# A change to a kernel

A Trainium2 kernel in raw Bass. Each change is traced through the code before it is run; then its result is given, and at the end why.

## The inputs

From the reference program:

~~~python
kernel_name = 'mk_gnn_preln_d2_gnn_r64_64d637'
~~~

The reference program's inputs, by name, type and shape:

~~~text
x: float32 [100000, 64]
src: int32 [50000]
dst: int32 [50000]
edge_attr_32: float32 [50000, 32]
edge_weight: float32 [50000]
L0_gnn_W_neigh: float32 [64, 64]
L0_gnn_b_neigh: float32 [64]
L0_gnn_W_self: float32 [64, 64]
L1_gnn_u: float32 [16, 1]
L1_gnn_W1: float32 [97, 128]
L1_gnn_b1: float32 [128]
L1_gnn_W2: float32 [128, 64]
L1_gnn_b2: float32 [64]
~~~

## The kernel

This version passes the check below. Parts that the changes do not touch are left out, as marked.

~~~python
import math
from contextlib import ExitStack
import concourse.bass as bass
from concourse import mybir
F32 = mybir.dt.float32
BF16 = mybir.dt.bfloat16
F16 = mybir.dt.float16
I32 = mybir.dt.int32
U32 = mybir.dt.uint32
ALU = mybir.AluOpType
ACT = mybir.ActivationFunctionType
AX = mybir.AxisListType.X
P = 128
GT = 8
DIGIT = 32
FLT_MAX = 3.4028234663852886e38
EPS = 1e-5
class Own:
    def __init__(self, sem, paced):
        self.sem, self.paced, self.done, self.n, self.at, self.per = sem, paced, 0, 0, None, 0
# ... lines 21 to 34 left out
    def skip(self):
        self.n += 1
        self.eng.sem_inc(self.sem, 1)
    def note(self, ins):
        self.n += 1
        ins.then_inc(self.sem, 1)
        value = self.done + self.n
        return value if self.at is None else self.at * self.per + value
    def __call__(self, ins):
        value = self.note(ins)
        self.eng.wait_ge(self.sem, value)
        if self.paced is not None and not isinstance(value, int):
            self.eng.sem_inc(self.paced, 1)
def graph_layers(nc, x, src, dst, attr, weight, w_neigh, b_neigh, w_self, u, w1, b1, w2, b2, out):
    N, D = x.shape
    E, DE = attr.shape
    HID = w1.shape[1]
    KU = 3 * DE
    FT = E // P
    TAIL = E - FT * P
    NW = -(-N // P)
    LASTN = N - (NW - 1) * P
    NG = 2 * (-(-(FT + 1) // (2 * GT)))
    NT = NG * GT
    FG = FT // GT
# ... lines 60 to 66 stand in the diff
    WF = (N // P) // GT
    WR = N // P - WF * GT
    MEAN = -(-E * P // N)
    CH = min(P, -(-(MEAN + 4 * math.isqrt(MEAN)) // 32) * 32)
    SL = CH
    HALF = GT // 2
    SB = max(n for n in range(GT, P + 1, GT) if NWP % n == 0)
    NB = NWP // SB
# ... lines 75 to 77 left out
    with ctx:
        def sb(name, shape, dt=F32):
            return ctx.enter_context(nc.sbuf_tensor(name, shape, dt))
        def sem(name):
            return ctx.enter_context(nc.semaphore(name))
        def dram(name, shape, dt=F32):
            return nc.dram_tensor(name, shape, dt, kind="Internal").ap()
        ROWS = E + P + 48
        by_win = dram("by_win", [SL * NWP + P * NT, RE])
        message = dram("message", [2 * ROWS, RM])
# ... lines 88 to 95 left out
        before = sb("before", [P, DIGIT])
        iota_d = sb("iota_d", [P, DIGIT], BF16)
        iota_n = sb("iota_n", [P, P])
        row_n = sb("row_n", [P, 1])
        trash = sb("trash", [P, NT])
        first_of = sb("first_of", [P, NW + GT])
# ... lines 102 to 120 left out
        c0b = sb("c0b", [P, D])
# ... lines 122 to 124 left out
        ew = sb("ew", [P, NT])
        src_f = sb("src_f", [P, NT])
        dst_f = sb("dst_f", [P, NT])
# ... lines 128 to 164 left out
        RX = 8
# ... lines 166 to 168 left out
        rest = sb("rest", [P, GT, D])
# ... lines 170 to 173 left out
        hT = [sb(f"hT{b}", [P, 4, P]) for b in range(2)]
        m_row = [sb(f"m_row{b}", [P, GT, RM]) for b in range(2)]
        idx_st = sb("idx_st", [P, GT], U32)
        fill = sb("fill", [ROWS - E >> 1, 2, RM])
# ... lines 178 to 181 left out
        arena = sb("arena", [P, 2 * SB * RE])
        kb = [arena[0:SL, b * SB * RE:(b + 1) * SB * RE].rearrange("p (w c) -> p w c", w=SB) for b in range(2)]
        left = [sb(f"left{b}", [SB, SL]) for b in range(2)]
# ... lines 185 to 195 left out
        ps = [ctx.enter_context(nc.psum_tensor(f"ps{n}", [P, 512], F32)) for n in range(8)]
        paced = {e: sem(f"paced_{e}") for e in ("sp", "pool", "act", "dve", "pe")}
        owns = {e: Own(sem(f"own_{e}"), paced[e] if e in ("pool", "act") else None) for e in ("pool", "act", "dve", "pe")}
# ... lines 199 to 211 left out
        def ranking(name):
            return {s: sem(f"{name}_{s}") for s in (
# ... lines 214 to 220 left out
        def one_hots(g, b, name):
            grid = iota_d[:, :].unsqueeze(1).to_broadcast([P, GT, DIGIT])
            hi = hi_b[name][:, bass.ds(g * GT, GT)].unsqueeze(2).to_broadcast([P, GT, DIGIT])
            lo = lo_b[name][:, bass.ds(g * GT, GT)].unsqueeze(2).to_broadcast([P, GT, DIGIT])
            nc.vector.tensor_tensor(oh_hi[b][:, :, :], grid, hi, ALU.is_equal)
            return nc.vector.tensor_tensor(oh_lo[b][:, :, :], grid, lo, ALU.is_equal)
        def ranked_tiles(g, b, name):
            nc.vector.tensor_copy(code_s[b][:, :], code_h[name][:, bass.ds(g * GT, GT)])
            return one_hots(g, b, name)
        def rank_dve(dve, own, r, name, index):
# ... lines 231 to 233 left out
            with dve.Fori(0, TRIPS) as i:
                own.loop(i, 2 * (7 if name == "dst" else 9))
                for b in range(2):
                    g = i * 2 + b
                    dve.wait_ge(r["eq"], g + 1)
                    for half in range(2):
                        last = nc.vector.tensor_tensor(
                            same[b][:, 4 * half:4 * half + 4, :], ps[2 * b + half][:, :].rearrange("p (k c) -> p k c", c=P),
                            code_h[name][:, bass.ds(g * GT + 4 * half, 4)].unsqueeze(2).to_broadcast([P, 4, P]), ALU.is_equal)
                    last.then_inc(r["same"], 1)
# ... lines 244 to 249 left out
                    dve.wait_ge(own.sem, scanned)
                    own(nc.vector.tensor_copy(begin_p[b][:, 0, :, :], begin[b][:, :, :]))
                    nc.vector.tensor_tensor(begin_p[b][:, 1, :, :], begin[b][:, :, :], begin_p[b][:, 0, :, :],
                                            ALU.subtract).then_inc(r["begin"], 1)
# ... lines 254 to 257 left out
                    if name == "dst":
                        own(nc.vector.tensor_scalar(index[:, bass.ds(g * GT, GT)], pos_f[:, :], float(ROWS), None, ALU.add))
                    else:
                        nc.vector.tensor_scalar(beyond_f[:, :], pos_f[:, :], float(SL), float(1 << 23), ALU.is_ge, ALU.mult)
                        own(nc.vector.scalar_tensor_tensor(pos_g[:, :], pos_f[:, :], float(NWP),
                                                           code_h[name][:, bass.ds(g * GT, GT)], ALU.mult, ALU.add))
                        own(nc.vector.tensor_tensor(pos_g[:, :], pos_g[:, :], beyond_f[:, :], ALU.add))
                        own(nc.vector.scalar_tensor_tensor(index[:, bass.ds(g * GT, GT)], pos_g[:, :], 0.0,
                                                           trash[:, bass.ds(g * GT, GT)], ALU.max, ALU.min))
# ... lines 267 to 269 left out
        def rank_pe(pe, r):
            with pe.Fori(0, TRIPS) as i:
                for b in range(2):
# ... lines 273 to 275 left out
                    for half in range(2):
                        bank = ps[2 * b + half]
                        nc.tensor.matmul(bank[:, :].rearrange("p (k c) -> p k c", c=P), identh[:, :],
                                         later[:, :].unsqueeze(1).to_broadcast([P, 4, P]), start=True, stop=False)
                        for k in range(4):
                            last = nc.tensor.matmul(
                                bank[:, P * k:P * k + P],
                                code_s[b][:, 4 * half + k:4 * half + k + 1].to_broadcast([P, P]),
                                identh[:, :], start=False, stop=(k == 3))
                    last.then_inc(r["eq"], 1)
                    pe.wait_ge(r["h_used"], g + 1)
                    for k in range(GT):
                        last = nc.tensor.matmul(h_ps[:, k, :], oh_hi[b][:, k, :], oh_lo[b][:, k, :],
                                                start=True, stop=True)
                    last.then_inc(r["h"], 1)
                    pe.wait_ge(r["t_used"], g + 1)
                    for k in range(GT):
                        last = nc.tensor.matmul(ps[4 + k // 4][0:DIGIT, P * (k % 4):P * (k % 4) + P],
                                                oh_hi[b][:, k, :], identb[:, :], start=True, stop=True)
                    last.then_inc(r["t"], 1)
# ... lines 296 to 300 left out
                    for k in range(GT):
                        for part in range(2):
                            last = nc.tensor.matmul(g_ps[:, k, :], ohT[b][:, k, :], begin_p[b][:, part, :, k],
                                                    start=(part == 0), stop=(part == 1))
                    last.then_inc(r["look"], 1)
        def rank_act(act, own, r):
# ... lines 307 to 310 left out
            def step(g, b, count):
# ... lines 312 to 316 left out
                own(nc.scalar.activation(hist[b][:, :, 1:GT + 1], h_ps.rearrange("p k l -> p l k"), ACT.Copy))
# ... lines 318 to 321 left out
                nc.scalar.activation(ohT[b][:, 0:4, :], ps[4][0:DIGIT, :].rearrange("p (k c) -> p k c", c=P), ACT.Copy)
                own(nc.scalar.activation(ohT[b][:, 4:8, :], ps[5][0:DIGIT, :].rearrange("p (k c) -> p k c", c=P), ACT.Copy))
# ... lines 324 to 333 left out
        ln = {s: sem(f"ln_{s}") for s in ("centred", "squared", "summed", "root")}
        def wide(a):
            return a.unsqueeze(2).to_broadcast([P, GT, D])
        def norm_centre(own, b, x):
            own(nc.vector.tensor_reduce(stat[b][:, 0, :], x[:, :, :], AX, ALU.add))
            own(nc.vector.tensor_scalar(stat[b][:, 1, :], stat[b][:, 0, :], 1.0 / D, None, ALU.mult))
            nc.vector.tensor_tensor(xc[b][:, :, :], x[:, :, :], wide(stat[b][:, 1, :]),
                                    ALU.subtract).then_inc(ln["centred"], 1)
# ... lines 342 to 344 left out
        def norm_scale(dve, own, b, count, scale):
            dve.wait_ge(ln["root"], count)
            own(nc.vector.reciprocal(stat[b][:, 2, :], stat[b][:, 3, :]))
            if scale is not None:
                own(nc.vector.tensor_tensor(stat[b][:, 2, :], stat[b][:, 2, :], scale, ALU.mult))
            return nc.vector.scalar_tensor_tensor(h[b][:, :, :], xc[b][:, :, :], 0.0, wide(stat[b][:, 2, :]),
                                                  ALU.max, ALU.mult)
        def norm_square(act, b, count):
            act.wait_ge(ln["centred"], count)
            nc.scalar.activation(sq[:, :, :], xc[b][:, :, :], ACT.Square).then_inc(ln["squared"], 1)
        def norm_root(act, b, count):
            act.wait_ge(ln["summed"], count)
            nc.scalar.activation(stat[b][:, 3, :], stat[b][:, 3, :], ACT.Sqrt, bias=eps_t[:, :],
                                 scale=1.0 / D).then_inc(ln["root"], 1)
        def transpose_h(pe, bank, b, done):
            for k in range(4):
# ... lines 361 to 366 stand in the diff
        made = {n: sem(f"made_{n}") for n in ("const", "pads", "wsT_ps", "wsT", "c0_ps", "hbias", "c0", "srcs", "rows",
                                              "counts", "starts", "messages", "zeros")}
        starts_out, counts_out = sem("starts_out"), sem("counts_out")
        filled, zeroed = sem("filled"), sem("zeroed")
        win_sent = sem("win_sent")
# ... lines 372 to 378 stand in the diff
        order_out = [sem(f"sort_out{b}") for b in range(2)]
        again_in, again_out, again_own = sem("again_in"), sem("again_out"), sem("again_own")
        message_pt = message[0:FT * P, :].rearrange("(p t) c -> p t c", p=P)
        win_rows = by_win[0:SL * NWP, :].rearrange("(s w) c -> s w c", w=NWP)
        EARLY = RX
        assert EARLY < MG
        def edge_load(eng, tile, source, what):
            eng.dma_start(tile[:, 0:FT], source[0:FT * P].rearrange("(p t) -> p t", p=P)).then_inc(loaded[what], 16)
# ... lines 387 to 390 left out
        with nc.Block() as block:
            @block.sync
            def _(sp):
# ... lines 394 to 402 left out
                edge_load(sp, ew, weight, "edges")
# ... lines 404 to 416 left out
                sp.dma_start(u0[:, :], u[0:1, :].to_broadcast([P, 1])).then_inc(loaded["weights"], 16)
                sp.dma_start(w2_sb[:, :], w2).then_inc(loaded["weights"], 16)
                sp.dma_start(b2b[:, :], b2.unsqueeze(0).to_broadcast([P, D])).then_inc(loaded["weights"], 16)
                sp.dma_start(bnb[:, :], b_neigh.unsqueeze(0).to_broadcast([P, D])).then_inc(loaded["weights"], 16)
                for table in (message[E:ROWS, :], message[ROWS + E:2 * ROWS, :]):
                    sp.dma_start(table.rearrange("(p a) c -> p a c", a=2), fill[:, :, :]).then_inc(filled, 16)
                sp.wait_ge(made["counts"], 1)
                sp.dma_start(starts_d[1, :].rearrange("(p l) -> p l", p=DIGIT), start_i["win"][:, :]).then_inc(counts_out, 16)
                sp.wait_ge(counts_out, 16)
                for n in range(NB):
                    sp.dma_start(win_n[:, n:n + 1],
# ... lines 428 to 434 stand in the diff
                        sp.dma_start(message_pt[:, FG * GT:FT, :], m_row[g % 2][:, 0:RT, :]).then_inc(msg_out[g % 2], 16)
                        sp.dma_start(message[FT * P:E, :], m_row[g % 2][0:TAIL, RT, :]).then_inc(msg_out[g % 2], 16)
                def take(n):
                    if n >= 2:
                        sp.wait_ge(srt["k_ps"], n - 1)
                    sp.dma_start(kb[n % 2][:, :, :], win_rows[:, n * SB:n * SB + SB, :]).then_inc(key_in[n % 2], 16)
                for g in range(EARLY):
# ... lines 442 to 451 left out
                for g in range(EARLY, MG):
# ... lines 453 to 456 left out
                sp.dma_start(starts[:, :, :], starts_d.unsqueeze(0)).then_inc(loaded["starts"], 16)
                for b in range(2):
                    sp.wait_ge(msg_out[b], 16 * (len(range(b, MG, 2)) + (b == FG % 2)))
# ... lines 460 to 465 left out
            def _(pool):
                own = own_waits(pool, "pool")
                nc.gpsimd.memset(src_i[:, :], -1)
                nc.gpsimd.memset(dst_i[:, :], -1)
                nc.gpsimd.memset(code_i[:, :], -1)
                nc.gpsimd.memset(next_i[:, :], N)
                nc.gpsimd.memset(ew[:, :], 0.0)
                nc.gpsimd.memset(wn2[:, :], 0.0)
# ... lines 474 to 480 stand in the diff
                    if full:
                        own(nc.gpsimd.affine_select(out=t[:, :], in_=t[:, :], compare_op=ALU.is_ge, fill=0.0,
                                                    base=0, pattern=[[-1, P]], channel_multiplier=1))
                    else:
                        own(nc.gpsimd.affine_select(out=t[:, :], in_=t[:, :], compare_op=ALU.not_equal, fill=1.0,
                                                    base=0, pattern=[[-1, P]], channel_multiplier=1))
                own(nc.gpsimd.memset(before[:, :], 1.0))
                own(nc.gpsimd.affine_select(out=before[:, :], in_=before[:, :], compare_op=ALU.is_gt, fill=0.0,
                                            base=0, pattern=[[1, DIGIT]], channel_multiplier=-1))
                for t, pattern, base, lane in ((iota_d, [[1, DIGIT]], 0, 0), (iota_n, [[1, P]], 0, 0),
                                               (first_of, [[P, NW + GT]], 0, 0), (row_n, [[0, 1]], 0, 1),
# ... lines 492 to 500 left out
                def gather(g):
                    if g >= RX:
                        pool.wait_ge(ln["centred"], g - RX + 1)
                    for t in range(g * GT, min(g * GT + GT, FT + 1)):
                        nc.gpsimd.indirect_dma_start(
                            out=xg[g % RX][:, t % GT, :], out_offset=None, in_=x,
                            in_offset=bass.IndirectOffsetOnAxis(ap=idx_src[:, t:t + 1], axis=0)).then_inc(x_here[g % RX], 16)
                def scatter(t):
                    parts = P if t < FT else TAIL
                    nc.gpsimd.indirect_dma_start(
                        out=by_win, out_offset=bass.IndirectOffsetOnAxis(ap=idx_win[0:parts, t:t + 1], axis=0),
                        in_=rows[0:parts, t, :], in_offset=None).then_inc(win_sent, 16)
                pool.wait_ge(made["srcs"], 1)
                for g in range(EARLY):
# ... lines 515 to 522 left out
                for g in range(EARLY, MG):
# ... lines 524 to 526 left out
                with pool.If(pool.value_load(unsorted_i[0:1, 0:1], min_val=0, max_val=1) > 0):
                    pool.wait_ge(r_dst["idx"], NG)
                    pool.wait_ge(made["messages"], 1)
                    def resend(g, n_in, count, parts):
# ... lines 531 to 533 left out
                        for k, part in enumerate(parts):
                            nc.gpsimd.indirect_dma_start(
                                out=message, out_offset=bass.IndirectOffsetOnAxis(ap=idx_st[0:part, k:k + 1], axis=0),
                                in_=m_row[0][0:part, k, :], in_offset=None).then_inc(again_out, 16)
                        pool.wait_ge(again_out, count)
                    for g in range(FG):
                        nc.gpsimd.dma_start(m_row[0][:, :, :], message_pt[:, g * GT:g * GT + GT, :]).then_inc(again_in, 16)
                        resend(g, (g + 1) * 16, (g + 1) * (16 * GT), [P] * GT)
                    nc.gpsimd.dma_start(m_row[0][:, 0:RT, :], message_pt[:, FG * GT:FT, :]).then_inc(again_in, 16)
                    nc.gpsimd.dma_start(m_row[0][0:TAIL, RT, :], message[FT * P:E, :]).then_inc(again_in, 16)
# ... lines 544 to 547 left out
            def _(dve):
# ... lines 549 to 575 left out
                own(nc.vector.tensor_copy(dst_f[:, :], dst_i[:, 0:NT]))
# ... lines 577 to 580 left out
                own(nc.vector.tensor_copy(hrelu_b[:, :], hrelu[:, :].to_broadcast([P, P])))
# ... lines 582 to 586 left out
                own(nc.vector.tensor_copy(c0b[:, :], ps[1][:, 0:D]))
                own(nc.vector.tensor_tensor(biasb[:, :], b2b[:, :], bnb[:, :], ALU.add))
                own(nc.vector.tensor_tensor(biasb[:, :], biasb[:, :], c0b[:, :], ALU.add))
                dve.sem_inc(made["c0"], 1)
                def message_of(g):
                    b, r = g % 2, g % RX
                    n = min(GT, FT + 1 - g * GT)
                    before_it = g // RX * 16 * GT
                    dve.wait_ge(x_here[r], before_it + 16 * n)
                    norm_centre(own, b, xg[r])
# ... lines 597 to 606 stand in the diff
                    dve.wait_ge(srt["k_ps"], n + 1)
                    own(nc.vector.scalar_tensor_tensor(left[0][:, :], k_ps[b], float(P), iota_n[0:SB, 0:SL], ALU.mult, ALU.add))
                    dve.sem_inc(srt["taken"], 1)
                    for r in range(SL // 8):
                        eight = order[:, 8 * r:8 * r + 8]
                        own(nc.vector.max(eight, left[r % 2][:, :]))
                        if r < SL // 8 - 1:
                            own(nc.vector.match_replace(left[1 - r % 2][:, :], eight, left[r % 2][:, :], -1.0))
# ... lines 615 to 628 left out
                        dve.wait_ge(srt["e_ps"], n)
                    own(nc.vector.tensor_tensor(last_k[:, 0:SL - 1], key_s[:, 0:SL - 1], key_s[:, 1:SL], ALU.not_equal))
                    own(nc.vector.tensor_tensor(last_k[:, 0:SL - 1], last_k[:, 0:SL - 1], key_s[:, 0:SL - 1], ALU.mult))
                    own(nc.vector.tensor_copy(last_k[:, SL - 1:SL], key_s[:, SL - 1:SL]))
                    own(nc.vector.tensor_scalar(last_k[:, :], last_k[:, :], win_ok[:, n:n + 1], -1.0, ALU.mult, ALU.add))
                    dve.sem_inc(srt["end"], 1)
                    dve.wait_ge(srt["e_ps"], n + 1)
                    own(nc.vector.tensor_copy(end_n[:, n * SB:n * SB + SB], z_ps))
                    dve.sem_inc(srt["kept"], 1)
                for g in range(EARLY):
                    message_of(g)
                dve.wait_ge(loaded["counts"], 16 * NB)
                own(nc.vector.tensor_scalar(win_ok[:, :], win_n[:, :], float(SL), None, ALU.is_le))
                for n in range(NB):
# ... lines 643 to 648 stand in the diff
                dve.sem_inc(hg["rows"], 1)
                dve.wait_ge(hg["base"], 1)
                own(nc.vector.tensor_scalar(unsorted_f[:, :], ps[4][0:DIGIT, 0:1], 1.0, None, ALU.min))
                own(nc.vector.tensor_copy(row_base[:, :], ps[6][0:DIGIT, 0:1]))
                own(nc.vector.tensor_scalar(table_off[:, :], unsorted_f[:, :], float(ROWS), None, ALU.mult))
                own(nc.vector.tensor_copy(unsorted_i[:, :], unsorted_f[0:1, :]))
                own(nc.vector.tensor_tensor_scan(inclusive[:, :], ones[0:DIGIT, 0:DIGIT], total[:, :],
                                                 row_base[:, :], ALU.mult, ALU.add))
                own(nc.vector.tensor_tensor(start0["dst"][:, :], inclusive[:, :], total[:, :], ALU.subtract))
# ... lines 658 to 664 left out
                with dve.Else():
                    dve.sem_inc(own.sem, own.done - before_if)
            @block.tensor
            def _(pe):
# ... lines 669 to 680 left out
                def message_of(g):
                    b = g % 2
                    pe.wait_ge(hg["oh"], g + 1)
                    for k in range(GT):
                        last = nc.tensor.matmul(ps[5][0:DIGIT, 0:DIGIT], oh_hi[b][:, k, :], oh_lo[b][:, k, :],
                                                start=(g == 0 and k == 0), stop=(g == MG - 1 and k == GT - 1))
                    last.then_inc(hg["used"], 1)
                    pe.wait_ge(msg["h"], g + 1)
                    transpose_h(pe, 3 * b, b, msg["hT_ps"])
                    pe.wait_ge(msg["hT"], g + 1)
                    if g >= 2:
                        pe.wait_ge(msg["row"], g - 1)
                    for k in range(4):
                        last = nc.tensor.matmul(ps[1 + b][:, P * k:P * k + P], hT[b][:, k, :], wn2[:, :],
                                                start=True, stop=True)
                    last.then_inc(msg["m_ps"], 1)
# ... lines 697 to 702 left out
                for g in range(EARLY):
# ... lines 704 to 712 left out
                for g in range(EARLY, MG):
# ... lines 714 to 720 left out
                pe.wait_ge(msg["row"], MG)
# ... lines 722 to 726 left out
            def _(act):
# ... lines 728 to 730 left out
                for n in range(ZC):
                    act.dma_start(zeros_d[n], zeros[:, :]).then_inc(zeroed, 16)
                rank_act(act, own, r_win)
                nc.scalar.activation(root_eps[:, :], eps_t[:, :], ACT.Sqrt)
                def message_of(g):
                    b = g % 2
                    norm_square(act, b, g + 1)
# ... lines 738 to 748 stand in the diff
                own.fold()
                done = own.done
                with act.If(act.value_load(unsorted_i[0:1, 0:1], min_val=0, max_val=1) > 0):
                    rank_act(act, own, r_dst)
                    own.fold()
                with act.Else():
                    act.sem_inc(own.sem, own.done - done)
        RING = 4
        AHEAD = 2
        flat = rows[:, :, :].rearrange("p t c -> p (t c)")
        def in_rows(at, k, c):
            return flat[:, at:at + k * c].rearrange("p (k c) -> p k c", k=k)
        XW, CW, AW, FW = GT * D, GT * RM, GT * RE, 2 * 3 * SL
# ... lines 762 to 767 stand in the diff
        assert 2 * RING * XW + RING * (CW + AW + FW) <= NT * RE
        taken = [0]
        def part_of(tile, parts, *shape):
            size = math.prod(shape)
            at = taken[0]
            taken[0] += size
            piece = tile[0:parts, at:at + size]
            if len(shape) == 1:
                return piece
            return piece.rearrange("p (k c) -> p k c", k=shape[0])
        perm = part_of(arena, SL, GT * SL)
# ... lines 779 to 786 stand in the diff
        s_in = [s_all[:, b * GT * SL:(b + 1) * GT * SL] for b in range(RING)]
        assert RING * GT * SL <= 2 * ZW
        o_bank, hT_bank, pp_bank, z_bank, v_bank = (0, 1), 2, 3, (4, 5, 6, 7), 2
        w = {n: sem(f"win_{n}") for n in ("x_short", "biased", "perm", "pp", "u", "z", "hid", "v_ps", "v", "sel", "pick",
                                          "picked", "h", "hT_ps", "hT", "o_ps", "y")}
        x_loaded = [sem(f"win_x_loaded{b}") for b in range(RING)]
        ch_loaded = [sem(f"win_ch_loaded{b}") for b in range(RING)]
        a_loaded = [sem(f"win_a_loaded{b}") for b in range(RING)]
        stored = [sem(f"win_stored{b}") for b in range(RING)]
        cn0 = MG
# ... lines 797 to 800 left out
        def nth(g):
            return g // RING + 1
        with nc.Block() as block:
            @block.sync
            def _(sp):
                at = [sp.alloc_register(f"at{k}") for k in range(GT)]
                for g in range(WG):
                    b = g % RING
                    sp.reg_load(at, starts[0:1, 0, g * GT:g * GT + GT])
                    if g >= RING:
                        sp.wait_ge(ln["centred"], cn0 + g - RING + 1)
                        sp.wait_ge(w["biased"], g - RING + 1)
# ... lines 813 to 819 left out
                    if g >= RING:
                        sp.wait_ge(w["picked"], g - RING + 1)
                    for k in range(GT):
                        sp.dma_start(chunk[b][0:CH, k, :], message[bass.ds(sp.snap(at[k]), CH), :]).then_inc(ch_loaded[b], 16)
            @block.gpsimd
            def _(pool):
                def load(g):
                    b = g % RING
                    if g >= RING:
                        pool.wait_ge(w["pp"], g - RING + 1)
                        pool.wait_ge(w["u"], g - RING + 1)
                    pool.dma_start(a_in[b][0:SL, :, :], win_rows[:, g * GT:g * GT + GT, :]).then_inc(a_loaded[b], 16)
                    pool.dma_start(s_in[b][:, :], slot_d[g * GT:g * GT + GT, :].rearrange("w s -> (w s)").unsqueeze(0)
                                   .to_broadcast([SL, GT * SL])).then_inc(a_loaded[b], 16)
                    for q in range(4):
                        two = flag_d[:, g * GT + 2 * q:g * GT + 2 * q + 2, :].rearrange("f w s -> f (w s)")
                        pool.dma_start(f_in[b][DE * q:DE * q + DE, :, :],
                                       two.unsqueeze(0).to_broadcast([DE, 3, 2 * SL])).then_inc(a_loaded[b], 16)
                for g in range(AHEAD):
                    load(g)
                for g in range(WG):
                    b = g % RING
# ... lines 842 to 844 left out
                    if g >= RING:
                        pool.wait_ge(stored[b], (nth(g) - 1) * 16)
                    nc.gpsimd.tensor_tensor(y[b][:, :, :], x_in[b][:, :, :], biasb[:, :].unsqueeze(1).to_broadcast([P, GT, D]),
                                            ALU.add).then_inc(w["biased"], 1)
            @block.vector
            def _(dve):
                own = own_waits(dve, "dve")
                def permute(g):
                    dve.wait_ge(a_loaded[g % RING], nth(g) * (16 * 6))
                    if g >= 1:
                        dve.wait_ge(w["pp"], g)
                    nc.vector.tensor_scalar(perm[:, :], s_in[g % RING][:, :], row_n[0:SL, 0:1], None,
                                            ALU.is_equal).then_inc(w["perm"], 1)
                def scans(g):
                    f = f_in[g % RING]
# ... lines 860 to 865 left out
                    dve.wait_ge(own.sem, summed)
                    nc.vector.tensor_tensor(means[:, :], sums[:, :], f[:, 2, :], ALU.mult).then_inc(w["u"], 1)
                    dve.wait_ge(own.sem, topped)
                def select(g):
                    if g >= 2:
                        dve.wait_ge(w["o_ps"], g - 1)
                    nc.vector.tensor_tensor(sel[g % 2][:, :, :], iota_n[0:SL, :].unsqueeze(1).to_broadcast([SL, GT, P]),
                                            end_n[:, g * GT:g * GT + GT].unsqueeze(2).to_broadcast([SL, GT, P]),
                                            ALU.is_equal).then_inc(w["sel"], 1)
                def picks(g):
                    b, c = g % RING, g % 2
                    n = min(GT, NW + GT - g * GT)
# ... lines 878 to 884 stand in the diff
                                            ALU.is_equal).then_inc(w["pick"], 1)
                def centre(g):
                    dve.wait_ge(x_loaded[g % RING], nth(g) * 16)
                    norm_centre(own, g % 2, x_in[g % RING])
                def finish(g):
                    b = g % RING
                    dve.wait_ge(w["o_ps"], g + 1)
                    dve.wait_ge(w["biased"], g + 1)
                    nc.vector.tensor_tensor(y[b][:, :, :], y[b][:, :, :],
                                            ps[o_bank[g % 2]][:, :].rearrange("p (k c) -> p k c", c=D),
                                            ALU.add).then_inc(w["y"], 1)
                def values(g):
# ... lines 897 to 905 stand in the diff
                norm_scale(dve, own, 0, cn0 + 1, None).then_inc(w["h"], 1)
                for g in range(WG):
                    scans(g)
                    if g + 1 < WG:
                        permute(g + 1)
                    select(g)
                    picks(g)
                    if g + 1 < WG:
# ... lines 914 to 919 left out
                    if g + 1 < WG:
                        norm_scale(dve, own, (g + 1) % 2, cn0 + g + 2, None).then_inc(w["h"], 1)
                finish(WG - 1)
            @block.tensor
            def _(pe):
                def permute(g):
                    b = g % RING
# ... lines 927 to 929 left out
                    for s in range(2):
                        for q in range(4):
                            k = 2 * q + s
                            last = nc.tensor.matmul(ps[pp_bank][DE * q:DE * q + DE, SL * s:SL * s + SL], a_in[b][0:SL, k, 0:DE],
                                                    perm[:, SL * k:SL * k + SL], start=True, stop=True,
                                                    tile_position=(0, DE * q))
                    last.then_inc(w["pp"], 1)
                def hidden(g):
# ... lines 938 to 940 left out
                    for j, part in enumerate((sums, tops, means)):
                        for q in range(4):
                            last = nc.tensor.matmul(
                                ps[z_bank[q]][:, 0:2 * SL],
                                w1r[DE * q:DE * q + DE, j, :],
                                part[DE * q:DE * q + DE, :],
                                start=(j == 0), stop=(j == 2), tile_position=(DE * q, 0))
                    last.then_inc(w["z"], 1)
                def outer(g):
                    pe.wait_ge(w["hid"], g + 1)
                    if g >= 1:
                        pe.wait_ge(w["v"], g)
                    for k in range(GT):
                        last = nc.tensor.matmul(ps[v_bank][0:SL, D * k:D * k + D], hid[:, SL * k:SL * k + SL], w2_sb[:, :],
                                                start=True, stop=True)
                    last.then_inc(w["v_ps"], 1)
                def neighbours(g):
# ... lines 958 to 973 stand in the diff
                    if g >= 1:
                        pe.wait_ge(w["hT"], g)
                    transpose_h(pe, hT_bank, g % 2, w["hT_ps"])
                def selves(g):
                    pe.wait_ge(w["hT"], g + 1)
                    if g >= 2:
                        pe.wait_ge(w["y"], g - 1)
                    for k in range(4):
                        nc.tensor.matmul(ps[o_bank[g % 2]][:, P * k:P * k + P], hT[g % 2][:, k, :], wsT2[:, :],
# ... lines 983 to 997 left out
            def _(act):
                def store(g):
                    b = g % RING
# ... lines 1001 to 1007 left out
                def relu(g):
# ... lines 1009 to 1011 left out
                    for q in range(4):
                        last = nc.scalar.activation(hid[:, 2 * SL * q:2 * SL * q + 2 * SL], ps[z_bank[q]][:, 0:2 * SL],
                                                    ACT.Relu, bias=hbias[:, :])
                    last.then_inc(w["hid"], 1)
# ... lines 1016 to 1018 left out
                def turned(g):
                    act.wait_ge(w["hT_ps"], g + 1)
                    evacuate_hT(hT_bank, g % 2, w["hT"])
# ... lines 1022 to 1032 left out
                for b in range(RING):
                    act.wait_ge(stored[b], 16 * (len(range(b, WG, RING)) + (b == (WG - 1) % RING)))
        more = {n: sem(f"more_{n}") for n in ("longest", "in", "near", "pick", "ps", "y", "out")}
        over = {n: sem(f"over_{n}") for n in ("in", "row", "out", "dve", "pe")}
        taken[0] = 0
        far = part_of(xg_all, P, RM)
        far_o = part_of(xg_all, P, D)
        far_a = part_of(xg_all, P, RE)
        far_near = part_of(xg_all, P, 1)
        far_pick = part_of(xg_all, P, P)
        far_pen = part_of(xg_all, P, P)
        far_all = part_of(xg_all, P, 4, P)
        far_top = part_of(xg_all, P, 4)
        acc = part_of(xg_all, P, RE)
        tops_n = part_of(xg_all, P, DE)
        u_n = part_of(xg_all, P, KU)
        uT_n = part_of(xg_all, KU, P)
        hid_n = part_of(xg_all, P, P)
        one_n = part_of(xg_all, P, 3)
        v_n = part_of(xg_all, P, D)
# ... lines 1053 to 1055 left out
        with nc.Block() as block:
            def beyond(eng, body, tile, close):
                eng.wait_ge(more["longest"], 1)
                with eng.If(eng.value_load(longest[0:1, 0:1], min_val=0, max_val=E) > CH):
# ... lines 1060 to 1064 left out
            def named(eng, what):
                return eng.alloc_register(f"{what}_{eng.engine}".replace(".", "_"))
            def each_beyond(eng, body):
                n_done = named(eng, "further")
                eng.reg_mov(n_done, 0)
                for lo, hi, size in ((0, NW - 1, P), (NW - 1, NW, LASTN)):
                    with eng.Fori(lo, hi) as v:
                        first = eng.value_load(starts[0:1, 0, bass.ds(v, 1)], min_val=0, max_val=ROWS + E)
                        behind = eng.value_load(starts[0:1, 0, bass.ds(v + 1, 1)], min_val=0, max_val=ROWS + E)
                        with eng.If(behind - first > CH):
                            with eng.Fori(first + CH, behind, CH) as at:
# ... lines 1076 to 1079 left out
            def each_window(eng, tile, close):
# ... lines 1081 to 1085 left out
                for lo, hi, size in ((0, NW - 1, P), (NW - 1, NW, LASTN)):
                    with eng.Fori(lo, hi) as v:
                        count = eng.value_load(starts[0:1, 1, bass.ds(v, 1)], min_val=0, max_val=E)
                        with eng.If(count > SL):
                            def one(t, last):
                                eng.reg_add(t_done, t_done, 1)
                                tile(t, last, v, eng.snap(t_done), eng.snap(w_done), eng.snap(d_done), eng.snap(p_done))
# ... lines 1093 to 1105 left out
            def _(sp):
                def body(at, v, size, count):
                    sp.dma_start(far[0:CH, :], message[bass.ds(at, CH), :]).then_inc(more["in"], 16)
                    sp.dma_start(far_o[0:size, :], out[bass.ds(v * P, size), :]).then_inc(more["in"], 16)
                    sp.wait_ge(more["y"], count)
                    sp.sem_inc(paced["sp"], 1)
                    sp.dma_start(out[bass.ds(v * P, size), :], far_o[0:size, :]).then_inc(more["out"], 16)
                    sp.wait_ge(more["out"], count * 16)
                    sp.sem_inc(paced["sp"], 1)
                def tile(t, last, v, tiles, wins, d, p):
                    sp.wait_ge(over["pe"], p)
                    sp.sem_inc(paced["sp"], 1)
                    if last:
                        sp.dma_start(far_a[0:TAIL, 0:DE], attr[FT * P:E, :]).then_inc(over["in"], 16)
                    else:
                        sp.dma_start(far_a[:, 0:DE], attr_pt[:, bass.ds(t, 1), :].rearrange("p o c -> p (o c)")).then_inc(over["in"], 16)
                def close(v, size, tiles, wins, d, p):
                    sp.dma_start(far_o[0:size, :], out[bass.ds(v * P, size), :]).then_inc(over["row"], 16)
                    sp.wait_ge(over["dve"], d + 11)
                    sp.sem_inc(paced["sp"], 1)
                    sp.dma_start(out[bass.ds(v * P, size), :], far_o[0:size, :]).then_inc(over["out"], 16)
                    sp.wait_ge(over["out"], wins * 16)
                    sp.sem_inc(paced["sp"], 1)
                beyond(sp, body, tile, close)
            @block.vector
            def _(dve):
# ... lines 1132 to 1141 stand in the diff
                def tile(t, last, v, tiles, wins, d, p):
                    dve.wait_ge(over["in"], tiles * 16)
                    nc.vector.tensor_tensor(far_near[:, :], src_f[:, t:t + 1] if last else src_f[:, bass.ds(t, 1)],
                                            first_of[:, bass.ds(v, 1)], ALU.subtract).then_inc(over["dve"], 1)
                    dve.wait_ge(over["dve"], d + 1)
                    nc.vector.tensor_scalar(far_pick[:, :], iota_n[:, :], far_near[:, 0:1], None,
                                            ALU.is_equal).then_inc(over["dve"], 1)
                    dve.wait_ge(over["pe"], p + 1)
# ... lines 1150 to 1153 left out
                    for r in range(8):
                        dve.wait_ge(over["pe"], p + (3 + r))
                        nc.vector.tensor_tensor(far_all[:, :, :], ps[3][:, :].rearrange("p (c e) -> p c e", e=P),
                                                far_pen[:, :].unsqueeze(1).to_broadcast([P, 4, P]), ALU.add).then_inc(over["dve"], 1)
# ... lines 1158 to 1163 left out
                def close(v, size, tiles, wins, d, p):
# ... lines 1165 to 1178 left out
                    nc.vector.tensor_tensor(v_n[:, :], ps[3][:, 0:D], c0b[:, :], ALU.subtract).then_inc(over["dve"], 1)
# ... lines 1180 to 1182 left out
                    dve.wait_ge(over["row"], wins * 16)
# ... lines 1184 to 1190 left out
                dve.wait_ge(over["dve"], 2)
                own(nc.vector.tensor_tensor(counts[:, 0, :], starts[:, 0, 1:NW + 1], starts[:, 0, 0:NW], ALU.subtract))
                own(nc.vector.tensor_copy(counts[:, 1, :], starts[:, 1, 0:NW]))
                own(nc.vector.tensor_reduce(longest[:, :], counts[:, :, :].rearrange("p n l -> p (n l)"), AX, ALU.max))
                dve.sem_inc(more["longest"], 1)
                beyond(dve, body, tile, close)
            @block.tensor
# ... lines 1198 to 1204 stand in the diff
                    nc.tensor.transpose(ps[2][:, 0:P], far_pick[:, :], ident[:, :]).then_inc(over["pe"], 1)
                    for r in range(8):
                        pe.wait_ge(over["dve"], d + (2 + 3 * r))
                        for c in range(4):
                            last_mm = nc.tensor.matmul(ps[3][:, P * c:P * c + P],
                                                       far_a[:, 4 * r + c:4 * r + c + 1].to_broadcast([P, P]), ident[:, :],
                                                       start=True, stop=True)
# ... lines 1212 to 1241 left out
~~~

## The check

Each version is built for the chip and then run in the instruction-level simulator with its race detector on. The run must end, and the outputs must be finite and agree with the reference within bounds. A version can fail by a data race, a semaphore race, a deadlock, NaN or inf, wrong values, a read of memory that it has not written, or a refusal by the build. The simulator fills memory that was never written with NaN and refuses most reads of bytes that still belong to an earlier tile.

## Change 1, to the kernel above

~~~diff
--- before.py
+++ after.py
@@ -60,7 +60,9 @@
     RT = FT - FG * GT
     MG = FG + 1
     RE = DE + 1
-    RM = D + 1
+    PARTS = 3
+    KEY = PARTS * D // 2
+    RM = KEY + 1
     LANES = DIGIT * DIGIT
     WG = -(-NW // GT)
     NWP = WG * GT
@@ -361,6 +363,13 @@
                 last = nc.tensor.transpose(ps[bank][:, P * k:P * k + P],
                                            h[b][:, 2 * k:2 * k + 2, :].rearrange("p a c -> p (a c)"), ident[:, :])
             last.then_inc(done, 1)
+        def split(own, part, value, left):
+            own(nc.vector.tensor_copy(part[:, :, 0, :], value))
+            own(nc.vector.tensor_tensor(left, value, part[:, :, 0, :], ALU.subtract))
+            own(nc.vector.tensor_copy(part[:, :, 1, :], left))
+            return nc.vector.tensor_tensor(part[:, :, 2, :], left, part[:, :, 1, :], ALU.subtract)
+        def parts_of(row):
+            return row.bitcast(BF16).rearrange("p k (s c) -> p k s c", s=PARTS)
         def evacuate_hT(bank, b, done):
             nc.scalar.activation(hT[b][:, :, :], ps[bank][:, :].rearrange("p (k c) -> p k c", c=P), ACT.Copy).then_inc(done, 1)
         loaded = {n: sem(f"loaded_{n}") for n in ("weights", "src", "edges", "attr", "starts", "counts", "keys")}
@@ -372,7 +381,7 @@
         r_win, r_dst = ranking("rank_win"), ranking("rank_dst")
         hg = {s: sem(f"hist_{s}") for s in ("oh", "used", "rows", "base")}
         x_here = [sem(f"x_here{b}") for b in range(RX)]
-        msg = {n: sem(f"msg_{n}") for n in ("h", "hT_ps", "hT", "m_ps", "key", "row")}
+        msg = {n: sem(f"msg_{n}") for n in ("h", "hT_ps", "hT", "m_ps", "row")}
         msg_out = [sem(f"msg_out{b}") for b in range(2)]
         srt = {n: sem(f"sort_{n}") for n in ("k_ps", "taken", "sorted", "end", "e_ps", "kept")}
         key_in = [sem(f"sort_in{b}") for b in range(2)]
@@ -428,7 +437,6 @@
                                  starts_d[1, n * SB:n * SB + SB].rearrange("(p o) -> p o", o=1)).then_inc(loaded["counts"], 16)
                 def store(g):
                     sp.wait_ge(msg["row"], g + 1)
-                    sp.wait_ge(msg["key"], g + 1)
                     if g < FG:
                         sp.dma_start(message_pt[:, g * GT:g * GT + GT, :], m_row[g % 2][:, :, :]).then_inc(msg_out[g % 2], 16)
                     else:
@@ -474,7 +482,7 @@
                 nc.gpsimd.memset(wsT2[:, :], 0.0)
                 nc.gpsimd.memset(fill[:, :, :], 0.0)
                 own(nc.gpsimd.memset(rows[:, FT:NT, :], 0.0))
-                own(nc.gpsimd.memset(fill[:, :, D:RM], -1.0))
+                own(nc.gpsimd.memset(fill[:, :, KEY:RM], -1.0))
                 pool.sem_inc(made["pads"], 1)
                 for t, full in ((ident, False), (identb, False), (identh, False), (later, True)):
                     own(nc.gpsimd.memset(t[:, :], 2048.0 if full else 0.0))
@@ -597,10 +605,17 @@
                     dve.wait_ge(hg["used"], g + 1)
                     one_hots(g, b, "dst").then_inc(hg["oh"], 1)
                     norm_sum(dve, b, g + 1)
+                    if g >= 1:
+                        keep(g - 1)
+                    norm_scale(dve, own, b, g + 1, ew[:, g * GT:g * GT + GT]).then_inc(msg["h"], 1)
+                def keep(g):
+                    b = g % 2
+                    dve.wait_ge(msg["m_ps"], g + 1)
                     if g >= 2:
                         dve.wait_ge(msg_out[b], 16 * (g // 2))
-                    nc.vector.tensor_copy(m_row[b][:, :, D], dst_f[:, g * GT:g * GT + GT]).then_inc(msg["key"], 1)
-                    norm_scale(dve, own, b, g + 1, ew[:, g * GT:g * GT + GT]).then_inc(msg["h"], 1)
+                    nc.vector.tensor_copy(m_row[b][:, :, KEY], dst_f[:, g * GT:g * GT + GT])
+                    split(own, parts_of(m_row[b][:, :, 0:KEY]), ps[1 + b][:, :].rearrange("p (k c) -> p k c", c=D),
+                          rest[:, :, :]).then_inc(msg["row"], 1)
                 def sort_batch(n):
                     b = n % 2
                     f = flags[b]
@@ -643,6 +658,7 @@
                     sort_batch(n)
                 for g in range(EARLY, MG):
                     message_of(g)
+                keep(MG - 1)
                 dve.wait_ge(hg["used"], MG + 2)
                 own(nc.vector.tensor_copy(total[:, :], ps[5][0:DIGIT, 0:DIGIT]))
                 own(nc.vector.tensor_reduce(row_total[:, :], total[:, :], AX, ALU.add))
@@ -738,11 +754,6 @@
                     norm_root(act, b, g + 1)
                     act.wait_ge(msg["hT_ps"], g + 1)
                     evacuate_hT(3 * b, b, msg["hT"])
-                    act.wait_ge(msg["m_ps"], g + 1)
-                    if g >= 2:
-                        act.wait_ge(msg_out[b], 16 * (g // 2))
-                    nc.scalar.activation(m_row[b][:, :, 0:D], ps[1 + b][:, :].rearrange("p (k c) -> p k c", c=D),
-                                         ACT.Copy).then_inc(msg["row"], 1)
                 for g in range(MG):
                     message_of(g)
                 act.wait_ge(made["starts"], 4)
@@ -762,6 +773,7 @@
         x_in = [in_rows(b * XW, GT, D) for b in range(RING)]
         y = [in_rows((RING + b) * XW, GT, D) for b in range(RING)]
         chunk = [in_rows(2 * RING * XW + b * CW, GT, RM) for b in range(RING)]
+        chunk_p = [parts_of(chunk[b][:, :, 0:KEY]) for b in range(RING)]
         a_in = [in_rows(2 * RING * XW + RING * CW + b * AW, GT, RE) for b in range(RING)]
         f_in = [in_rows(2 * RING * XW + RING * (CW + AW) + b * FW, 3, 2 * SL)
                 for b in range(RING)]
@@ -779,8 +791,12 @@
         sums, tops, means = (part_of(arena, P, 2 * SL) for _ in range(3))
         hid = part_of(arena, P, GT * SL)
         v_sb = part_of(arena, SL, GT, D)
-        sel = [part_of(arena, SL, GT, P) for _ in range(2)]
-        pick = [part_of(arena, SL, GT, P) for _ in range(2)]
+        v_left = part_of(arena, SL, GT, D)
+        v_part = parts_of(part_of(arena, SL, GT, KEY))
+        one_hot = [part_of(arena, SL, GT, P).rearrange("p k c -> p (k c)").bitcast(BF16)
+                   .rearrange("p (n k c) -> p n k c", n=2, c=P) for _ in range(2)]
+        sel = [one_hot[b][:, 0, :, :] for b in range(2)]
+        pick = [one_hot[b][:, 1, :, :] for b in range(2)]
         near = [part_of(arena, SL, GT) for _ in range(2)]
         assert taken[0] <= 2 * SB * RE
         s_all = zeros[0:SL, :].bitcast(BF16)
@@ -878,7 +894,7 @@
                     dve.wait_ge(ch_loaded[b], nth(g) * (16 * GT))
                     if g >= 2:
                         dve.wait_ge(w["picked"], g - 1)
-                    own(nc.vector.tensor_tensor(near[c][:, :], chunk[b][0:CH, :, D], first_of[0:CH, g * GT:g * GT + GT],
+                    own(nc.vector.tensor_tensor(near[c][:, :], chunk[b][0:CH, :, KEY], first_of[0:CH, g * GT:g * GT + GT],
                                                 ALU.subtract))
                     nc.vector.tensor_tensor(pick[c][:, :, :], iota_n[0:CH, :].unsqueeze(1).to_broadcast([CH, GT, P]),
                                             near[c][:, :].unsqueeze(2).to_broadcast([CH, GT, P]),
@@ -897,9 +913,9 @@
                     dve.wait_ge(w["v_ps"], g + 1)
                     if g >= 1:
                         dve.wait_ge(w["o_ps"], g)
-                    nc.vector.tensor_tensor(v_sb[:, :, :], ps[v_bank][0:SL, :].rearrange("p (k c) -> p k c", c=D),
-                                            c0b[0:SL, :].unsqueeze(1).to_broadcast([SL, GT, D]),
-                                            ALU.subtract).then_inc(w["v"], 1)
+                    own(nc.vector.tensor_tensor(v_sb[:, :, :], ps[v_bank][0:SL, :].rearrange("p (k c) -> p k c", c=D),
+                                                c0b[0:SL, :].unsqueeze(1).to_broadcast([SL, GT, D]), ALU.subtract))
+                    split(own, v_part, v_sb[:, :, :], v_left[:, :, :]).then_inc(w["v"], 1)
                 permute(0)
                 centre(0)
                 norm_sum(dve, 0, cn0 + 1)
@@ -958,16 +974,18 @@
                     b, c = g % RING, g % 2
                     pe.wait_ge(w["pick"], g + 1)
                     for k in range(GT):
-                        last = nc.tensor.matmul(ps[o_bank[c]][:, D * k:D * k + D], pick[c][:, k, :], chunk[b][0:CH, k, 0:D],
-                                                start=False, stop=False)
+                        for n in range(PARTS):
+                            last = nc.tensor.matmul(ps[o_bank[c]][:, D * k:D * k + D], pick[c][:, k, :], chunk_p[b][0:CH, k, n, :],
+                                                    start=False, stop=False)
                     last.then_inc(w["picked"], 1)
                 def edges(g):
                     c = g % 2
                     pe.wait_ge(w["sel"], g + 1)
                     pe.wait_ge(w["v"], g + 1)
                     for k in range(GT):
-                        last = nc.tensor.matmul(ps[o_bank[c]][:, D * k:D * k + D], sel[c][:, k, :], v_sb[:, k, :],
-                                                start=False, stop=(k == GT - 1))
+                        for n in range(PARTS):
+                            last = nc.tensor.matmul(ps[o_bank[c]][:, D * k:D * k + D], sel[c][:, k, :], v_part[:, k, n, :],
+                                                    start=False, stop=(k == GT - 1 and n == PARTS - 1))
                     last.then_inc(w["o_ps"], 1)
                 def turn(g):
                     pe.wait_ge(w["h"], g + 1)
@@ -1132,10 +1150,10 @@
                 own = own_waits(dve, "dve")
                 def body(at, v, size, count):
                     dve.wait_ge(more["in"], count * 32)
-                    nc.vector.tensor_tensor(far_near[0:CH, :], far[0:CH, D:RM], first_of[0:CH, bass.ds(v, 1)],
+                    nc.vector.tensor_tensor(far_near[0:CH, :], far[0:CH, KEY:RM], first_of[0:CH, bass.ds(v, 1)],
                                             ALU.subtract).then_inc(more["near"], 1)
                     dve.wait_ge(more["near"], count)
-                    nc.vector.tensor_scalar(far_pick[0:CH, :], iota_n[0:CH, :], far_near[0:CH, 0:1], None,
+                    nc.vector.tensor_scalar(far_pick[0:CH, 0:P // 2].bitcast(BF16), iota_n[0:CH, :], far_near[0:CH, 0:1], None,
                                             ALU.is_equal).then_inc(more["pick"], 1)
                     dve.wait_ge(more["ps"], count)
                     nc.vector.tensor_tensor(far_o[0:size, :], far_o[0:size, :], ps[1][0:size, 0:D], ALU.add).then_inc(more["y"], 1)
@@ -1198,7 +1216,11 @@
             def _(pe):
                 def body(at, v, size, count):
                     pe.wait_ge(more["pick"], count)
-                    nc.tensor.matmul(ps[1][:, 0:D], far_pick[0:CH, :], far[0:CH, 0:D], start=True, stop=True).then_inc(more["ps"], 1)
+                    far_parts = far[0:CH, 0:KEY].bitcast(BF16)
+                    for n in range(PARTS):
+                        last = nc.tensor.matmul(ps[1][:, 0:D], far_pick[0:CH, 0:P // 2].bitcast(BF16), far_parts[:, D * n:D * n + D],
+                                                start=(n == 0), stop=(n == PARTS - 1))
+                    last.then_inc(more["ps"], 1)
                 def tile(t, last, v, tiles, wins, d, p):
                     pe.wait_ge(over["dve"], d + 2)
                     nc.tensor.matmul(ps[1][:, 0:RE], far_pick[:, :], far_a[:, :], start=True, stop=True).then_inc(over["pe"], 1)
~~~

### Trace

**1. Hunks in order.**
- Constants: KEY = 3·D/2, RM = KEY + 1 (was D + 1). This touches `message`, `m_row`, `fill`, `chunk`, `far`.
- New `split` and `parts_of`: three bf16 parts of an fp32 tile, and the bf16 view.
- `msg` loses semaphore "key".
- SP `store` loses the "key" wait and keeps `msg["row"]`.
- `fill` gets its -1 in column KEY.
- DVE `message_of` calls `keep(g - 1)`. `keep` waits `m_ps` and `msg_out`, writes `m_row[b]` through `rest` from `ps[1 + b]`, and increments "row".
- `keep(MG - 1)` follows the last message.
- ACT loses the `m_ps` and `msg_out` waits, the evacuation and the "row" increment.
- `chunk_p` is a view of `chunk`. The arena gets `v_left`, `v_part` and packed `one_hot`.
- `picks` reads column KEY. `values` splits `v_sb`.
- PE `neighbours` and `edges` run three bf16 matmuls per tile.
- The far path uses KEY, a bf16 `far_pick` and three matmuls.

**2. Shapes.** `o_bank` holds GT·D = 512 columns, so D = 64, KEY = 96 and RM = 97. A row's first 96 fp32 words are 192 bf16 values, viewed as `(s c)` with s = 3, c = 64. In the far path `far_parts[:, D * n:D * n + D]` gives 0:64, 64:128, 128:192, the same order. Row pitch is 388 bytes, a multiple of 4, so the bf16 views are element-aligned. Column 96 holds the key in `m_row`, `chunk`, `far` and `fill` alike.

**3. `split` on DVE.** Is part 0 complete before the subtraction reads it? `own(nc.vector.tensor_copy(part[:, :, 0, :], value))` waits on its own completion, and so do the next two. The last reads `left` and part 1, both already waited for. In the subtraction only `value` is PSUM, one PSUM tensor input, which the Trainium skill allows. Outputs are bf16 in SBUF, so the 4-byte PSUM write rule does not apply. Three bf16 parts keep nearly all of an fp32 mantissa, and a one-hot stationary operand of 0 and 1 is exact in bf16, so precision closes.

**4. `m_row` and `ps[1 + b]`.** `keep(g)` for g >= 2 waits `msg_out[b]` at 16·(g // 2). At g = 2 that is 16, the one store of g = 0; at g = 6 it is 48, the stores of 0, 2 and 4. PE at g >= 2 waits "row" at g - 1, so `keep(g - 2)` has read that bank. The key copy precedes the split on the strict-FIFO DVE queue, and "row" is on the split's last instruction, after three waited ones. The buffers close.

**5. Waits removed from ACT.** Did `m_ps` protect `hT[b]`? ACT overwrites `hT[b]` for g after `act.wait_ge(msg["hT_ps"], g + 1)`. PE's transposes for g follow its matmuls for g - 2, and the tensor engine page says matmuls complete in program order. `h[b]` is rewritten after `ln["root"]`, which ACT raises after its earlier `hT_ps` waits. Both close without the removed wait.

**6. The lag inside early messages.** "row" = g + 1 now comes from `keep(g)`, run within DVE `message_of(g + 1)`.
- Trip 0: no keep; "h" reaches 1, "row" is 0.
- Trip 1: `keep(0)` waits `m_ps` 1. PE needs "h" 1 and "hT" 1, both available. "row" becomes 1.
- Trip 4: `keep(3)` waits `m_ps` 4; PE at g = 3 needs "row" 2, already 3. "row" becomes 4.
- Trip 7: `keep(6)`; "row" becomes 7.

No cycle arises within these trips. The last message overall is served by `keep(MG - 1)`.

**7. The boundary at EARLY = RX = 8.** After trip 7 DVE leaves `for g in range(EARLY)` with "row" at 7, although group 7 has been handed to PE. `keep(7)`, which would make 8, runs only in `message_of(8)`, placed after `win_ok` and the whole `for n in range(NB)` sort loop. Before the change ACT raised "row" to 8 regardless of DVE's sorting.

Who needs 8 before the sort ends? SP's `store(7)` has `sp.wait_ge(msg["row"], g + 1)`, that is 8. SP has the same division: `for g in range(EARLY):`, then omitted lines, then `for g in range(EARLY, MG):`. Both `store` and `take` are defined just before the first loop. The loop bodies are left out, but SP's message ranges are the evident place for `store(g)`, with the takes between the two ranges.

**8. Does the sort need SP past that point?** `sort_batch(0)` waits `srt["k_ps"]` >= 1. That result is formed from `kb[0]`, which only `take(0)` fills: `sp.dma_start(kb[n % 2][:, :, :], win_rows...)` on SP. If SP issues stores 0..7 before `take(0)`, the cycle is:
- SP is at `store(7)`, waiting for "row" 8.
- DVE is at `sort_batch(0)`, waiting for `k_ps` 1.
- PE waits for the keys of `kb[0]`, which SP has not loaded.
- "row" 8 lies behind DVE's sort loop.

Can another engine break it? ACT no longer increments "row", and the only printed increment is in `keep`. The counts load precedes `store` in SP's stream, so DVE does pass `loaded["counts"]` and reaches the sort. `assert EARLY < MG` puts `keep(7)` in the second DVE range, and `keep(MG - 1)` comes later still. The cycle does not depend on timing. One unprinted link is that `store(7)` stands before `take(0)`.

**9. Window block.** `one_hot` allots 8·128 fp32 words, or 2·8·128 bf16, matching `n=2 k c`. Against the old four tiles of 1024 words, two remain; `v_left` adds 512 and `v_part` 768, so the arena shrinks by 768 words. `chunk` grows by 4·8·32 = 1024 words inside `rows`, and the assertion's bound depends on NT, which is not worked out here. `v_part` is rewritten after `dve.wait_ge(w["o_ps"], g)`, and PE reads it after `w["v"]`, raised by the split's last write. `chunk` reuse still waits "picked", now on the third matmul of the last tile.

**10. Matmul groups.** `neighbours` keeps start=False, and stop=True moves to the last part of the last tile in `edges`; the PSUM page says `last_mm` has no observable effect. In the far path start is only at n = 0, so parts 1 and 2 accumulate in `ps[1]`. Both operands are bf16 there. `far_pick` is rewritten as full fp32 in `tile` before its fp32 reads.

**11. Weighing.** Arithmetic, views and buffer reuse close. The fault met first is the delayed "row" of group 7: SP's early store would wait on a DVE evacuation standing behind a sort that needs SP's later loads. The forecast is a deadlock, with uncertainty in the unprinted SP loop body.

Verdict before the run: it deadlocks (chance of passing: 27 in 100).

### Result

The version deadlocked.

~~~text
DeadlockException: Deadlock detected!
simulate(): machine quiescent with 30 timeline(s) still parked — deadlock:
  core 0 I-117: parked on SemWait { wait: SyncWait { sync_type: semaphore, id: 180, ant_name: Some("msg_row"), wait_mode: sem_ge_imm, wait_value: Some(8), wait_reg: None }, receive_overhead_ns: 0 }
  core 0 I-1929: parked on SemWait { wait: SyncWait { sync_type: semaphore, id: 109, ant_name: Some("ln_centred"), wait_mode: sem_ge_imm, wait_value: Some(9), wait_reg: None }, receive_overhead_ns: 8 }
  core 0 I-4641: parked on SemWait { wait: SyncWait { sync_type: semaphore, id: 183, ant_name: Some("sort_k_ps"), wait_mode: sem_ge_imm, wait_value: Some(1), wait_reg: None }, receive_overhead_ns: 7 }
  core 0 I-6836: parked on SemWait { wait: SyncWait { sync_type: semaphore, id: 189, ant_name: Some("sort_in0"), wait_mode: sem_ge_imm, wait_value: Some(16), wait_reg: None }, receive_overhead_ns: 29 }
  core 0 I-8000: parked on SemWait { wait: SyncWait { sync_type: semaphore, id: 109, ant_name: Some("ln_centred"), wait_mode: sem_ge_imm, wait_value: Some(9), wait_reg: None }, receive_overhead_ns: 8 }
[cut]
~~~

## Trying a fix

Steps 7 and 8 hold: `msg_row` 8 is `store(7)`, `sort_k_ps` 1 is `sort_batch(0)`, and `sort_in0` 16 is the load behind that store. Both `ln_centred` 9 waits need group 8; the list is cut. The repair must run `keep(7)` before sorting, exactly once.

~~~diff
--- before.py
+++ after.py
@@ -606,5 +606,5 @@
                     one_hots(g, b, "dst").then_inc(hg["oh"], 1)
                     norm_sum(dve, b, g + 1)
-                    if g >= 1:
+                    if g >= 1 and g != EARLY:
                         keep(g - 1)
                     norm_scale(dve, own, b, g + 1, ew[:, g * GT:g * GT + GT]).then_inc(msg["h"], 1)
@@ -653,4 +653,5 @@
                 for g in range(EARLY):
                     message_of(g)
+                keep(EARLY - 1)
                 dve.wait_ge(loaded["counts"], 16 * NB)
                 own(nc.vector.tensor_scalar(win_ok[:, :], win_n[:, :], float(SL), None, ALU.is_le))
~~~

`keep(7)` needs `m_ps` 8 and `msg_out[1]` 48, which early PE work and the stores of groups 1, 3 and 5 supply. It raises "row" to 8 before sorting. Skipping it at g = 8 keeps one increment per group, so later counts stay MG in total. The remaining risk is a fault that the deadlock hid in the bf16 views, the packed one-hots or an omitted use of `rest` or the banks. Steps 9 and 10 make that less likely. Chance of passing: 82 in 100.

The patched version passed the check.

The run confirms that `keep(7)` before the sort ends the deadlock, though the patched version was not run on a chip. It cures the fault and gives up the one-message lag at this cut. "The repair must run `keep(7)` before sorting" is too strong: SP could also issue `store(7)` after its takes, a repair that was not run. The wait on `sort_k_ps` 1 is printed in `sort_batch`. The try stated flatly that the load for `sort_in0` stands behind `store(7)`, though the SP loop bodies and the wait on `sort_in0` are left out.

## Why change 1 failed

Each engine's stream meets its semaphore waits in program order, so an increment placed behind a wait cannot help to satisfy that wait. Before the change ACT evacuated group 7 and raised "row" to 8 on its own queue, with no wait on DVE's sort. A chip's queues would hang here too: the Trainium skill's page on debugging hangs lists an unsatisfiable set of semaphore waits as a cause.

The trace in hindsight. Steps 7 and 8 decided it, and they hold. The placement of `store(7)` before `take(0)` rested on SP loop bodies that are left out; step 8 said so, and the message bears it out. Step 3 is wrong in one detail: it calls the outputs of `split` bf16, but the first subtraction writes `left`, which is fp32. That tile is in SBUF too, so the PSUM write rule still does not apply. Recounted: 4·8·128 words become 2·8·128 plus 512 plus 768, a fall of 768, as step 9 says. The rows assertion it left open is settled by the build reaching the simulator. The patched version keeps the same split, views and matmuls, so those closures stand in the simulator on the paths that ran.

To carry over. When a software-pipelined stage is moved to another engine with a one-trip lag, check each place where the loop is cut by other work: if that work depends on a queue that waits for the last trip before the cut, drain that trip before the work, or move that queue's wait behind what the work needs from it.
